# Per-head score matmuls on 32-row slices of the query and key tiles in the attention phase

A Trainium2 kernel in raw Bass, reviewed for correctness before it was run.

## The reference

~~~python
import numpy as np
import jax
import jax.numpy as jnp
def _softmax(x, axis=-1):
    return jax.nn.softmax(x, axis=axis)
def _gelu(x):
    return jax.nn.gelu(x, approximate=True)
def _silu(x):
    return jax.nn.silu(x)
def _sigmoid(x):
    return jax.nn.sigmoid(x)
def _layernorm(x, axis=-1, eps=1e-05):
    m = jnp.mean(x, axis=axis, keepdims=True)
    v = jnp.var(x, axis=axis, keepdims=True)
    return (x - m) / jnp.sqrt(v + eps)
def _scatter_add(tgt, idx, src, axis=0):
    return tgt.at[idx].add(src)
def _segment_sum(src, seg, n):
    return jax.ops.segment_sum(src, seg, n)
kernel_name = 'mk_lm_tower_d1_tok_ids2048_r4_9b2d18'
def setup_inputs(seed: int=0):
    np.random.seed(seed)
    _w = jnp.asarray
    def _rec_inputs():
        import jax
        import jax.numpy as jnp
        _rk = jax.random.key(seed)
        x = jax.random.randint(jax.random.fold_in(_rk, 1), (64, 128), 0, 127998, jnp.int32)
        return x
    x = _rec_inputs()
    def _L0_tok_setup():
        import jax, jax.numpy as jnp
        import numpy as np
        VOCAB, D_MODEL, RANK = (32000, 512, 16)
        B, S = (4, 1024)
        key = jax.random.key(seed)
        k1, k2, k3, k4 = jax.random.split(key, 4)
        x = jax.random.randint(k1, (B, S), 0, VOCAB, dtype=jnp.int64)
        base_weight = jax.random.normal(k2, (VOCAB, D_MODEL), dtype=jnp.float32) * 0.02
        lora_A = jax.random.normal(k3, (RANK, VOCAB), dtype=jnp.float32) * 0.02
        lora_B = jax.random.normal(k4, (D_MODEL, RANK), dtype=jnp.float32) * 0.02
        return {'x': x, 'base_weight': base_weight, 'lora_A': lora_A, 'lora_B': lora_B}
    _L0_tok_all = _L0_tok_setup()
    _L0_tok_in = {k: v for k, v in _L0_tok_all.items() if k in ('base_weight', 'lora_A', 'lora_B')}
    del _L0_tok_all
    def _L0_attn_setup():
        import jax, jax.numpy as jnp
        import numpy as np
        import math
        D_MODEL = 512
        N_HEADS = 16
        Q_PROJ = D_MODEL // 4
        KV_PROJ = D_MODEL // 4
        DH = D_MODEL // N_HEADS
        LN_EPS = 1e-05
        def _layernorm(x, gamma, beta):
            mu = jnp.mean(x, axis=-1, keepdims=True)
            var = jnp.var(x, axis=-1, keepdims=True)
            return (x - mu) * jax.lax.rsqrt(var + LN_EPS) * gamma + beta
        key = jax.random.key(seed)
        ks = jax.random.split(key, 7)
        B, S = (2, 512)
        x = jax.random.normal(ks[0], (B, S, D_MODEL), dtype=jnp.float32)
        W_dq = 0.01 * jax.random.normal(ks[1], (D_MODEL, Q_PROJ), dtype=jnp.float32)
        W_uq = 0.01 * jax.random.normal(ks[2], (Q_PROJ, D_MODEL), dtype=jnp.float32)
        W_dkv = 0.01 * jax.random.normal(ks[3], (D_MODEL, KV_PROJ), dtype=jnp.float32)
        W_ukv = 0.01 * jax.random.normal(ks[4], (KV_PROJ, 2 * D_MODEL), dtype=jnp.float32)
        W_o = 0.01 * jax.random.normal(ks[5], (D_MODEL, D_MODEL), dtype=jnp.float32)
        q_ln_g = jnp.ones((Q_PROJ,), jnp.float32)
        q_ln_b = jnp.zeros((Q_PROJ,), jnp.float32)
        kv_ln_g = jnp.ones((KV_PROJ,), jnp.float32)
        kv_ln_b = jnp.zeros((KV_PROJ,), jnp.float32)
        return {'x': x, 'W_dq': W_dq, 'W_uq': W_uq, 'q_ln_g': q_ln_g, 'q_ln_b': q_ln_b, 'W_dkv': W_dkv, 'W_ukv': W_ukv, 'kv_ln_g': kv_ln_g, 'kv_ln_b': kv_ln_b, 'W_o': W_o}
    _L0_attn_all = _L0_attn_setup()
    _L0_attn_in = {k: v for k, v in _L0_attn_all.items() if k in ('W_dq', 'W_uq', 'q_ln_g', 'q_ln_b', 'W_dkv', 'W_ukv', 'kv_ln_g', 'kv_ln_b', 'W_o')}
    del _L0_attn_all
    def _L0_ffn_setup():
        import jax, jax.numpy as jnp
        import numpy as np
        B, S, EMB = (4, 512, 512)
        LAT, HID = (128, 256)
        E, K = (16, 8)
        SCALE = 2.5
        def _w(key, shape, fan_in):
            return jax.random.normal(key, shape, jnp.float32) * fan_in ** (-0.5)
        def _sqrelu(x):
            return jnp.square(jax.nn.relu(x))
        key = jax.random.key(seed)
        ks = jax.random.split(key, 11)
        return {'x': jax.random.normal(ks[0], (B, S, EMB), jnp.float32), 'sw1': _w(ks[1], (HID, EMB), EMB), 'swg': _w(ks[2], (HID, EMB), EMB), 'sw2': _w(ks[3], (EMB, HID), HID), 'rw1': _w(ks[4], (E, HID, LAT), LAT), 'rwg': _w(ks[5], (E, HID, LAT), LAT), 'rw2': _w(ks[6], (E, LAT, HID), HID), 'Wg': _w(ks[7], (E, EMB), EMB), 'Wdown': _w(ks[8], (LAT, EMB), EMB), 'Wup': _w(ks[9], (EMB, LAT), LAT), 'biases': jnp.zeros((E,), jnp.float32)}
    _L0_ffn_all = _L0_ffn_setup()
    _L0_ffn_in = {k: v for k, v in _L0_ffn_all.items() if k in ('sw1', 'swg', 'sw2', 'rw1', 'rwg', 'rw2', 'Wg', 'Wdown', 'Wup', 'biases')}
    del _L0_ffn_all
    return {'x': x, 'L0_tok_base_weight': _L0_tok_in['base_weight'], 'L0_tok_lora_A': _L0_tok_in['lora_A'], 'L0_tok_lora_B': _L0_tok_in['lora_B'], 'L0_attn_W_dq': _L0_attn_in['W_dq'], 'L0_attn_W_uq': _L0_attn_in['W_uq'], 'L0_attn_q_ln_g': _L0_attn_in['q_ln_g'], 'L0_attn_q_ln_b': _L0_attn_in['q_ln_b'], 'L0_attn_W_dkv': _L0_attn_in['W_dkv'], 'L0_attn_W_ukv': _L0_attn_in['W_ukv'], 'L0_attn_kv_ln_g': _L0_attn_in['kv_ln_g'], 'L0_attn_kv_ln_b': _L0_attn_in['kv_ln_b'], 'L0_attn_W_o': _L0_attn_in['W_o'], 'L0_ffn_sw1': _L0_ffn_in['sw1'], 'L0_ffn_swg': _L0_ffn_in['swg'], 'L0_ffn_sw2': _L0_ffn_in['sw2'], 'L0_ffn_rw1': _L0_ffn_in['rw1'], 'L0_ffn_rwg': _L0_ffn_in['rwg'], 'L0_ffn_rw2': _L0_ffn_in['rw2'], 'L0_ffn_Wg': _L0_ffn_in['Wg'], 'L0_ffn_Wdown': _L0_ffn_in['Wdown'], 'L0_ffn_Wup': _L0_ffn_in['Wup'], 'L0_ffn_biases': _L0_ffn_in['biases']}
def reference(x, L0_tok_base_weight, L0_tok_lora_A, L0_tok_lora_B, L0_attn_W_dq, L0_attn_W_uq, L0_attn_q_ln_g, L0_attn_q_ln_b, L0_attn_W_dkv, L0_attn_W_ukv, L0_attn_kv_ln_g, L0_attn_kv_ln_b, L0_attn_W_o, L0_ffn_sw1, L0_ffn_swg, L0_ffn_sw2, L0_ffn_rw1, L0_ffn_rwg, L0_ffn_rw2, L0_ffn_Wg, L0_ffn_Wdown, L0_ffn_Wup, L0_ffn_biases):
    import jax
    import jax.numpy as jnp
    def _L0_tok_ref(x, base_weight, lora_A, lora_B):
        import jax, jax.numpy as jnp
        import numpy as np
        VOCAB, D_MODEL, RANK = (32000, 512, 16)
        B, S = (4, 1024)
        base_out = base_weight[x]
        ar = lora_A.T[x]
        lora_out = jnp.einsum('bsr,dr->bsd', ar, lora_B)
        return base_out + lora_out
    def _L0_attn_ref(x, W_dq, W_uq, q_ln_g, q_ln_b, W_dkv, W_ukv, kv_ln_g, kv_ln_b, W_o):
        import jax, jax.numpy as jnp
        import numpy as np
        import math
        D_MODEL = 512
        N_HEADS = 16
        Q_PROJ = D_MODEL // 4
        KV_PROJ = D_MODEL // 4
        DH = D_MODEL // N_HEADS
        LN_EPS = 1e-05
        def _layernorm(x, gamma, beta):
            mu = jnp.mean(x, axis=-1, keepdims=True)
            var = jnp.var(x, axis=-1, keepdims=True)
            return (x - mu) * jax.lax.rsqrt(var + LN_EPS) * gamma + beta
        B, S, D = x.shape
        H, dh = (N_HEADS, DH)
        cq = _layernorm(x @ W_dq, q_ln_g, q_ln_b)
        Q = cq @ W_uq
        ckv = _layernorm(x @ W_dkv, kv_ln_g, kv_ln_b)
        KV = ckv @ W_ukv
        K, V = (KV[..., :D], KV[..., D:])
        q = Q.reshape(B, S, H, dh).transpose(0, 2, 1, 3)
        k = K.reshape(B, S, H, dh).transpose(0, 2, 1, 3)
        v = V.reshape(B, S, H, dh).transpose(0, 2, 1, 3)
        scores = jnp.einsum('bhqd,bhkd->bhqk', q, k) / math.sqrt(float(dh))
        causal = jnp.tril(jnp.ones((S, S), dtype=bool))
        scores = jnp.where(causal, scores, -jnp.inf)
        attn = jax.nn.softmax(scores, axis=-1)
        o = jnp.einsum('bhqk,bhkd->bhqd', attn, v)
        o = o.transpose(0, 2, 1, 3).reshape(B, S, D)
        return o @ W_o.T
    def _L0_ffn_ref(x, sw1, swg, sw2, rw1, rwg, rw2, Wg, Wdown, Wup, biases):
        import jax, jax.numpy as jnp
        import numpy as np
        B, S, EMB = (4, 512, 512)
        LAT, HID = (128, 256)
        E, K = (16, 8)
        SCALE = 2.5
        def _w(key, shape, fan_in):
            return jax.random.normal(key, shape, jnp.float32) * fan_in ** (-0.5)
        def _sqrelu(x):
            return jnp.square(jax.nn.relu(x))
        b, s, d = x.shape
        x2 = x.reshape(-1, d)
        shared = x2 @ sw1.T * _sqrelu(x2 @ swg.T) @ sw2.T
        xl = x2 @ Wdown.T
        probas = jax.nn.sigmoid(x2 @ Wg.T)
        _, idx = jax.lax.top_k(probas + biases, K)
        p = jnp.take_along_axis(probas, idx, axis=-1)
        p = p / p.sum(-1, keepdims=True) * SCALE
        T = x2.shape[0]
        w_dense = jnp.zeros((T, E), x2.dtype).at[jnp.arange(T)[:, None], idx].add(p)
        acc = jnp.zeros_like(xl)
        for e in range(E):
            ye = xl @ rw1[e].T * _sqrelu(xl @ rwg[e].T) @ rw2[e].T
            acc = acc + w_dense[:, e:e + 1] * ye
        out = shared + acc @ Wup.T
        return out.reshape(b, s, d)
    h = _L0_tok_ref(x, L0_tok_base_weight, L0_tok_lora_A, L0_tok_lora_B)
    h = h + _L0_attn_ref(_layernorm(h, axis=-1), L0_attn_W_dq, L0_attn_W_uq, L0_attn_q_ln_g, L0_attn_q_ln_b, L0_attn_W_dkv, L0_attn_W_ukv, L0_attn_kv_ln_g, L0_attn_kv_ln_b, L0_attn_W_o)
    h = h + _L0_ffn_ref(_layernorm(h, axis=-1), L0_ffn_sw1, L0_ffn_swg, L0_ffn_sw2, L0_ffn_rw1, L0_ffn_rwg, L0_ffn_rw2, L0_ffn_Wg, L0_ffn_Wdown, L0_ffn_Wup, L0_ffn_biases)
    return h
_drawn_inputs = setup_inputs
def setup_inputs(seed=0):
    import zlib
    import numpy as np
    out = dict(_drawn_inputs(seed))
    spreads = {'L0_attn_q_ln_g': (1.0, 0.6),
     'L0_attn_q_ln_b': (0.0, 0.8),
     'L0_attn_kv_ln_g': (1.0, 0.2),
     'L0_attn_kv_ln_b': (0.0, 0.1),
     'L0_ffn_biases': (0.0, 0.1)}
    factors = {'L0_attn_W_dq': 3.629, 'L0_attn_W_uq': 3.798}
    for name, (base, spread) in spreads.items():
        noise = np.random.default_rng([zlib.crc32(name.encode()), seed]).standard_normal(out[name].shape)
        drawn = base * np.exp(spread * noise) if base else spread * noise
        out[name] = jnp.asarray(drawn.astype(out[name].dtype))
    for name, factor in factors.items():
        out[name] = (out[name] * factor).astype(out[name].dtype)
    return out
~~~

## The kernel before

This version passed the check below.

Parts that the change does not touch are left out, as marked.

~~~python
import concourse.bass as bass
from concourse import mybir
from contextlib import ExitStack
F32 = mybir.dt.float32
F32R = mybir.dt.float32r
BF16 = mybir.dt.bfloat16
I32 = mybir.dt.int32
ALU = mybir.AluOpType
ACT = mybir.ActivationFunctionType
AX = mybir.AxisListType
P = 128
D = 512
DC = D // P
VOCAB, RANK = 32000, 16
HEADS = 16
DH = D // HEADS
HPC = P // DH
SEQS = 64
TILES = 4
TOK = TILES * P
GROUPS = SEQS // TILES
EPS = 1e-5
RSQRT_MAGIC = 0x5F3759DF
NEWTON_OPS = 4 + 3 * 4
MASKED = -1e30
W_DQKV = 0
W_UQ = W_DQKV + DC * 256
W_UK = W_UQ + D
W_UV = W_UK + D
W_O = W_UV + D
W_ATTN = W_O + DC * D
W_PIECES = (slice(0, W_UQ), slice(W_UQ, W_O), slice(W_O, W_ATTN))
# ... lines 33 to 60 left out
SLOTS = TILES * DC
INV_LAG, NORM_LAG, T_LAG, PV_LAG = 1, 1, 2, 4
MIDWAY = {0: (("q", 1), ("art", 0)), 1: (("v", 0), ("q", 3)), 2: (("q", 2), ("k", 1)),
          3: (("v", 1), ("h", 3)), 5: (("v", 2),), 6: (("out", 0),), 9: (("out", 3),), 12: (("wd", 0),),
          13: (("wd", 1),), 15: (("q", 0),)}
END = {0: (("h", 0),), 1: (("art", 1), ("h", 1)), 2: (("h", 2),), 3: (("k", 2),), 4: (("v", 3),),
       6: (("k", 3),), 7: (("out", 1),), 8: (("out", 2), ("xt", 0)), 9: (("ct", 0), ("ct", 1)),
       10: (("xt", 1), ("xt", 2)), 12: (("xt", 3),), 13: (("k", 0),)}
FRONT = ("art", "h", "xt", "wd")
STATS_AT, NORM_AT, C_NORM_AT, SPLIT_AT = (3, 5), 8, 4, 14
C_SEED_AT = 0
O_HI_AT = {2: 2, 4: 3, 10: 0, 13: 1}
O_LO_AT = {3: 2, 4: 3, 10: 0, 15: 1}
GATHER_AT, RSTD_AT, C_RSTD_AT = 10, 6, 1
INVERT_FIRST = (0, 4, 5, 6, 8, 9, 10, 13, 14, 15)
ON_DVE = (("art", 1), ("q", 0), ("q", 2), ("v", 0))
K_ON_DVE = (1, 3, 1, 3)
DRAINS = 2
ACT_AHEAD = (("art", 0), ("k", 1), ("q", 1), ("q", 3), ("v", 1))
DVE_AHEAD = ()
ACT_BEHIND = (("k", 3),)
DVE_BEHIND = (("k", 0), ("k", 2), ("k", 3), ("xt", 1), ("xt", 2))
# ... lines 83 to 109 left out
def attention_phase(nc, table, tok, lora_b, w_attn, ln, h2):
    with ExitStack() as ctx:
        def sb(name, shape, dt):
            return ctx.enter_context(nc.sbuf_tensor(name, shape, dt))
        def pb(name, shape, dt):
            return ctx.enter_context(nc.psum_tensor(name, shape, dt))
        def sem(name):
            return ctx.enter_context(nc.semaphore(name))
        ident = sb("ident", [P, P], F32)
        ident_r = sb("ident_r", [P, P], F32R)
        ident_b = sb("ident_b", [P, P], BF16)
        mask = sb("mask", [P, HPC, P], BF16)
        gains = sb("gains", [P, 4], F32)
        w_hi = sb("w_hi", [P, W_ATTN], F32R)
# ... lines 124 to 147 left out
        cT_lo = sb("cT_lo", [P, 2, TOK], F32R)
        qT = sb("qT", [P, DC, TOK], F32)
        k_diag = sb("k_diag", [P, DC, TILES, HPC, P], F32)
        raw = k_diag[:, :, :, :, :].rearrange("p a b c d -> p (a b c d)")[:, 0:W_ATTN]
        v = sb("v", [P, TILES, D], F32)
        probs = sb("probs", [P, 4, HPC, P], F32)
        nmax = sb("nmax", [P, 4, HPC], F32)
        total = sb("total", [P, 4, HPC], F32)
        inv = sb("inv", [P, 4, HPC], F32)
        pT = sb("pT", [P, 2, HPC * P], F32)
        oT_hi = sb("oT_hi", [P, DC, TOK], F32R)
        oT_lo = sb("oT_lo", [P, DC, TOK], F32R)
        ps_s = pb("ps_s", [P, 2, HPC, P], F32)
        ps_t = pb("ps_t", [P, 2, HPC * P], F32)
        ps_o = pb("ps_o", [P, 2, TOK], F32)
        work = pb("work", [P, 2, 512], F32)
# ... lines 164 to 190 left out
        c_done = sem("c_done")
        scores_full = sem("scores_full")
        max_done = sem("max_done")
        exp_done = sem("exp_done")
# ... lines 195 to 204 left out
        dve_passed = sem("dve_passed")
        pool_passed = sem("pool_passed")
        sp_passed = sem("sp_passed")
        block = ctx.enter_context(nc.Block())
        def full(engine, n, part, i):
            bank, before = place(n, part, i)
            engine.wait_ge(work_full[bank], before + 1)
        def empty(engine, n, part, i):
            bank, before = place(n, part, i)
            at_least(engine, work_free[bank], DRAINS * before)
        def drained(engine, n, part, i):
            bank, before = place(n, part, i)
            engine.wait_ge(work_free[bank], DRAINS * (before + 1))
        def half_drained(engine, n, part, i):
            bank, before = place(n, part, i)
            engine.wait_ge(work_free[bank], DRAINS * before + 1)
        def bank_of(n, part, i):
            return work[:, place(n, part, i)[0], :]
        def was_read(instruction, n, part, i, drains=DRAINS):
            instruction.then_inc(work_free[place(n, part, i)[0]], drains)
        def slots_of(n):
            return range(0 if any(is_turn(n, k) for k in (-2, -1, GROUPS)) else SLOTS)
        def has_slot(n, slot):
            if slot < 0:
                return not any(is_turn(n, k) for k in (-2, -1, 0))
            return slot in slots_of(n)
        @block.sync
        def _(sp):
            sp.dma_start(tok_raw[:, :], tok).then_inc(tok_loaded, 16)
            for r in range(3):
                sp.dma_start(lora_raw[r * RANK:(r + 1) * RANK, :], lora_b).then_inc(lora_loaded, 16)
            sp.dma_start(gains[:, :], ln).then_inc(loaded, 16)
            for i, cols in enumerate(W_PIECES):
                sp.dma_start(raw[:, cols], w_attn[:, cols]).then_inc(w_loaded[i], 16)
            sp.wait_ge(lora_split, 2)
            sp.dma_start(lora_hi[RANK:2 * RANK, :].bitcast(F32),
                         lora_lo[RANK:2 * RANK, :].bitcast(F32)).then_inc(lora_placed, 16)
            def turn(n):
                for i in range(TILES + 1):
                    if i < TILES and has_part(n, "out", i):
                        bank, before = place(n, "out", i)
                        wait_alone(sp, work_free[bank], DRAINS * (before + 1), sp_passed)
                        sp.dma_start(h2[bass.ds((n - 1) * TOK + i * P, P), :],
                                     res[:, i, :]).then_inc(stored[i], 16)
                    t = i - 1
                    if t < 0:
                        continue
                    if slots_of(n):
                        wait_alone(sp, stored[t], 16 * n, sp_passed)
                        wait_alone(sp, res_kept[t], 16 * (n + 1), sp_passed)
                        sp.dma_start(res[:, t, :],
                                     h2[bass.ds(n * TOK + t * P, P), :]).then_inc(res_loaded[t], 16)
                    if has_part(n, "h", 0):
                        bank, before = place(n, "h", t)
                        wait_alone(sp, work_free[bank], DRAINS * (before + 1), sp_passed)
                        sp.dma_start(h2[bass.ds((n + 2) * TOK + t * P, P), :],
                                     h[:, t, :]).then_inc(res_kept[t], 16)
            for n in (-2, -1, 0):
                turn(n)
            with sp.Fori(1, GROUPS - 2) as n:
                turn(n)
            for n in range(GROUPS - 2, GROUPS + 1):
                turn(n)
            for t in range(TILES):
                sp.wait_ge(stored[t], 16 * GROUPS)
        @block.gpsimd
        def _(pool):
            pool.memset(ident[:, :], 0.0).then_inc(consts, 1)
            pool.memset(mask[:, :, :], 0.0).then_inc(consts, 1)
            pool.wait_ge(consts, 2)
            pool.affine_select(out=ident[:, :], in_=ident[:, :], compare_op=ALU.not_equal, fill=1.0,
                               base=0, pattern=[[-1, P]], channel_multiplier=1).then_inc(ident_done, 1)
            pool.affine_select(out=mask[:, :, :], in_=mask[:, :, :], compare_op=ALU.is_ge, fill=MASKED,
                               base=0, pattern=[[0, HPC], [-1, P]],
                               channel_multiplier=1).then_inc(ident_done, 1)
            pool.wait_ge(tok_step, 4)
            def gather(g):
                pool.tensor_copy(tok_now[:, :], tok_fix[:, bass.ds(g * TILES, TILES)]).then_inc(tok_picked, 1)
                wait_alone(pool, tok_picked, g + 1, pool_passed)
                for t in range(TILES):
                    pool.indirect_dma_start(
                        out=gath[:, t, :], out_offset=None, in_=table,
                        in_offset=bass.IndirectOffsetOnAxis(ap=tok_now[:, t:t + 1], axis=0),
                    ).then_inc(gathered[t], 16)
            def wait_gathered(g):
                for t in range(TILES):
                    pool.wait_ge(gathered[t], 16 * (g + 1))
            def newton_of(base, n):
                rsqrt_steps(pool, newton, base, nw[:, 1, 0:n], nw[:, 3, 0:n], nw[:, 4, 0:n],
                            pool_passed)
            def normalise_probs(n, s):
                pool.wait_ge(inv_done, SLOTS * n + s + 1)
                pool.tensor_tensor(probs[:, s % 4, :, :], probs[:, s % 4, :, :],
                                   inv[:, s % 4, :].rearrange("p (h o) -> p h o", o=1).to_broadcast([P, HPC, P]),
                                   ALU.mult).then_inc(probs_done, 1)
            def turn(n):
                for step in range(SLOTS):
                    if has_slot(n, step - NORM_LAG):
                        normalise_probs(n, step - NORM_LAG)
                    if step == GATHER_AT and has_part(n, "h", 0) and not is_turn(n, GROUPS - 3):
                        wait_gathered(n + 2)
                        drained(pool, n, "h", TILES - 1)
                        gather(n + 3)
                        if is_turn(n, -2):
                            pool.wait_ge(w_lo_done, len(W_PIECES))
                            pool.memset(k_diag[:, :, :, :, :], 0.0).then_inc(k_zeroed, 1)
                    if step == RSTD_AT and has_part(n, "h", 0):
                        newton_of(2 * NEWTON_OPS * (n + 2), TILES)
                    if step == C_RSTD_AT and has_part(n, "ct", 0):
                        newton_of(2 * NEWTON_OPS * (n + 1) + NEWTON_OPS, 2 * TILES)
            gather(0)
            for n in (-2, -1, 0):
                turn(n)
            with pool.Fori(1, GROUPS - 3) as n:
                turn(n)
            for n in range(GROUPS - 3, GROUPS + 1):
                turn(n)
        @block.tensor
        def _(pe):
            def split_matmul(out, lhs, rhs, first, last):
                (a_hi, a_lo), (b_hi, b_lo) = lhs, rhs
                pe.matmul(out, a_hi, b_hi, start=first, stop=False)
                pe.matmul(out, a_hi, b_lo, start=False, stop=False)
                return pe.matmul(out, a_lo, b_hi, start=False, stop=last)
            def wts(col, n):
                return w_hi[:, col:col + n], w_lo[:, col:col + n]
            def pair(hi, lo, i, lo_, hi_):
                return hi[:, i, lo_:hi_], lo[:, i, lo_:hi_]
            def ar_turn(n, j):
                if j == 0:
                    pe.wait_ge(ar_split, 3 * (n + 3))
                bank = bank_of(n, "art", j)
                for t in (2 * j, 2 * j + 1):
                    mm = pe.transpose(bank[:, (t % 2) * P:(t % 2 + 1) * P].bitcast(F32R),
                                      ar[:, t, :], ident_r[:, :])
                return mm
            def embed(n, t):
                if t % 2 == 0:
                    drained(pe, n, "art", t // 2)
                if is_turn(n, -2) and t == 0:
                    pe.wait_ge(lora_placed, 16)
                return pe.matmul(bank_of(n, "h", t), arT[:, t * P:(t + 1) * P], lora_hi[:, :],
                                 start=True, stop=True)
            def x_turn(n, t):
                pe.wait_ge(xn_done, TILES * (n + 2) + t + 1)
                bank = bank_of(n, "xt", t)
                for m in range(DC):
                    mm = pe.transpose(bank[:, m * P:(m + 1) * P], xn[:, t, m * P:(m + 1) * P],
                                      ident[:, :])
                return mm
            def down(n, j):
                bank = bank_of(n, "wd", j)
                if is_turn(n, -2) and j == 0:
                    pe.wait_ge(w_lo_done, 1)
                for t in (2 * j, 2 * j + 1):
                    drained(pe, n, "xt", t)
                    for m in range(DC):
                        mm = split_matmul(bank[:, (t % 2) * 256:(t % 2 + 1) * 256],
                                          pair(xT_hi, xT_lo, m, t * P, (t + 1) * P),
                                          wts(W_DQKV + m * 256, 256), m == 0, m == DC - 1)
                return mm
            def c_turn(n, j):
                pe.wait_ge(c_done, n + 2)
                bank = bank_of(n, "ct", j)
                for t in range(TILES):
                    mm = pe.transpose(bank[:, t * P:(t + 1) * P], c[:, t, j * P:(j + 1) * P],
                                      ident[:, :])
                return mm
            def up(n, part, i):
                if is_turn(n, -1):
                    pe.wait_ge(w_lo_done, 2)
                elif is_turn(n, 0) and part == "v":
                    pe.wait_ge(w_lo_done, len(W_PIECES))
                if i == 0 and part != "v":
                    pe.wait_ge(cT_lo_done, 2 * (n + 1) + (1 if part == "q" else 2))
                if part == "v":
                    a, b = pair(cT_hi, cT_lo, 1, i * P, (i + 1) * P), wts(W_UV, D)
                else:
                    a = wts((W_UQ if part == "q" else W_UK) + i * P, P)
                    b = pair(cT_hi, cT_lo, int(part == "k"), 0, TOK)
                return split_matmul(bank_of(n, part, i), a, b, True, True)
            def out_proj(n, t):
                pe.wait_ge(oT_lo_done, DC * n)
                for m in range(DC):
                    mm = split_matmul(bank_of(n, "out", t), pair(oT_hi, oT_lo, m, t * P, (t + 1) * P),
                                      wts(W_O + m * D, D), m == 0, m == DC - 1)
                return mm
            def scores(n, s):
                m, t = divmod(s, TILES)
                if t == 0:
                    drained(pe, n - (m == 0), "q", m)
                    drained(pe, n - (m == 0), "k", m)
                at_least(pe, exp_done, SLOTS * n + s - 1)
                pe.matmul(ps_s[:, s % 2, :, :], ident_b[:, :], mask[:, :, :], start=True, stop=False,
                          skip_group_check=True)
                pe.matmul(ps_s[:, s % 2, :, :], qT[:, m, t * P:(t + 1) * P], k_diag[:, m, t, :, :],
                          start=False, stop=True, skip_group_check=True).then_inc(scores_full, 1)
            def probs_turn(n, s):
                pe.wait_ge(probs_done, SLOTS * n + s + 1)
                at_least(pe, pT_done, SLOTS * n + s - 1)
                for j in range(HPC):
                    mm = pe.transpose(ps_t[:, s % 2, j * P:(j + 1) * P], probs[:, s % 4, j, :], ident[:, :])
                mm.then_inc(pT_full, 1)
            def heads_out(n, s):
                m, t = divmod(s, TILES)
                if m == 0:
                    drained(pe, n, "v", t)
                if t == 0:
                    at_least(pe, oT_lo_done, DC * n + m - 1)
                pe.wait_ge(pT_done, SLOTS * n + s + 1)
                for j in range(HPC):
                    f = (m % DC) * P + j * DH
                    mm = pe.matmul(ps_o[j * DH:(j + 1) * DH, m % 2, t * P:(t + 1) * P],
                                   v[:, t, f:f + DH], pT[:, s % 2, j * P:(j + 1) * P],
                                   start=True, stop=True)
                mm.then_inc(o_full, 1)
            def work_on(n, uses):
                for part, i in uses:
                    if has_part(n, part, i):
                        empty(pe, n, part, i)
                        if part == "art":
                            mm = ar_turn(n, i)
                        elif part == "h":
                            mm = embed(n, i)
                        elif part == "xt":
                            mm = x_turn(n, i)
                        elif part == "wd":
                            mm = down(n, i)
                        elif part == "ct":
                            mm = c_turn(n, i)
                        elif part == "out":
                            mm = out_proj(n, i)
                        else:
                            mm = up(n, part, i)
                        mm.then_inc(work_full[place(n, part, i)[0]], 1)
            def turn(n):
                for step in range(SLOTS):
                    if step > 0 and has_slot(n, step):
                        scores(n, step)
                    work_on(n, MIDWAY.get(step, ()))
                    if has_slot(n, step - T_LAG):
                        probs_turn(n, step - T_LAG)
                    if has_slot(n, step - PV_LAG):
                        heads_out(n, step - PV_LAG)
                    if step == 0 and has_slot(n, 0):
                        scores(n, 0)
                    work_on(n, END.get(step, ()))
            pe.wait_ge(ident_conv, 2)
            for n in (-2, -1, 0):
                turn(n)
            with pe.Fori(1, GROUPS - 2) as n:
                turn(n)
            for n in range(GROUPS - 2, GROUPS + 1):
                turn(n)
        @block.scalar
        def _(act):
            def ar_copy(n, j):
                was_read(act.activation(arT[:, 2 * j * P:(2 * j + 2) * P],
                                        bank_of(n, "art", j)[0:3 * RANK, 0:2 * P], ACT.Copy), n, "art", j)
            def x_hi(n, t):
                act.activation(xT_hi[:, :, t * P:(t + 1) * P],
                               bank_of(n, "xt", t).rearrange("p (m k) -> p m k", m=DC),
                               ACT.Copy).then_inc(xT_hi_done, 1)
            def c_hi(n, j):
                if j == 0:
                    full(act, n, "ct", j)
                else:
                    half_drained(act, n, "ct", j)
                was_read(act.activation(cT_hi[:, j, :], bank_of(n, "ct", j), ACT.Identity,
                                        scale=gains[:, 2 * j:2 * j + 1],
                                        bias=gains[:, 2 * j + 1:2 * j + 2]), n, "ct", j, 1)
            def c_copy(n, j):
                was_read(act.activation(c[:, 2 * j:2 * j + 2, :].rearrange("p t k -> p (t k)"),
                                        bank_of(n, "wd", j), ACT.Copy), n, "wd", j)
            def q_copy(n, i):
                was_read(act.activation(qT[:, i, :], bank_of(n, "q", i), ACT.Copy, scale=DH ** -0.5),
                         n, "q", i)
            def k_copy(n, i):
                if is_turn(n, -1):
                    act.wait_ge(k_zeroed, 1)
                for j in range(K_ON_DVE[i], HPC):
                    op = act.activation(k_diag[j * DH:(j + 1) * DH, i, :, j, :],
                                        bank_of(n, "k", i)[j * DH:(j + 1) * DH, :].rearrange("p (t k) -> p t k", t=TILES),
                                        ACT.Copy)
                was_read(op, n, "k", i, 1)
            def v_copy(n, t):
                was_read(act.activation(v[:, t, :], bank_of(n, "v", t), ACT.Copy), n, "v", t)
            def exps(n, s):
                act.wait_ge(max_done, SLOTS * n + s + 1)
                at_least(act, pT_full, SLOTS * n + s - 3)
                for j in range(HPC):
                    e = act.activation(probs[:, s % 4, j, :], ps_s[:, s % 2, j, :], ACT.Exp,
                                       bias=nmax[:, s % 4, j:j + 1], accum_out=total[:, s % 4, j:j + 1])
                e.then_inc(exp_done, 1)
            def pT_copy(n, s):
                act.wait_ge(pT_full, SLOTS * n + s + 1)
                at_least(act, o_full, SLOTS * n + s - 1)
                act.activation(pT[:, s % 2, :], ps_t[:, s % 2, :], ACT.Copy).then_inc(pT_done, 1)
            def o_hi(n, m):
                if m == 0 and has_part(n, "out", TILES - 1):
                    full(act, n, "out", TILES - 1)
                act.wait_ge(o_full, SLOTS * (n - (m >= 2)) + TILES * (m + 1))
                act.activation(oT_hi[:, m, :], ps_o[:, m % 2, :], ACT.Copy).then_inc(oT_hi_done, 1)
            def read_work(n, uses):
                for part, i in uses:
                    if part == "ct" and has_part(n, part, i):
                        c_hi(n, i)
                    elif (has_part(n, part, i) and part in ("art", "xt", "wd", "q", "k", "v")
                          and (part, i) not in ON_DVE):
                        full(act, n, part, i)
                        if part == "art":
                            ar_copy(n, i)
                        elif part == "xt":
                            x_hi(n, i)
                        elif part == "wd":
                            c_copy(n, i)
                        elif part == "q":
                            q_copy(n, i)
                        elif part == "k":
                            k_copy(n, i)
                        else:
                            v_copy(n, i)
            def turn(n):
                for step in range(SLOTS):
                    if step > 0 or not is_turn(n, -2):
                        read_work(n - (step == 0), end_of(step - 1, ACT_BEHIND, False))
                    read_work(n, midway_of(step, ACT_AHEAD, True))
                    if step in O_HI_AT and has_slot(n, 0 if O_HI_AT[step] < 2 else -1):
                        o_hi(n, O_HI_AT[step])
                    if has_slot(n, step):
                        exps(n, step)
                    if step > 0 or not is_turn(n, -2):
                        read_work(n - (step == 0), end_of(step - 1, ACT_BEHIND, True))
                    read_work(n, midway_of(step, ACT_AHEAD, False))
                    if has_slot(n, step - T_LAG):
                        pT_copy(n, step - T_LAG)
            for i, cols in enumerate(W_PIECES):
                act.wait_ge(w_loaded[i], 16)
                act.activation(w_hi[:, cols], raw[:, cols], ACT.Copy).then_inc(w_hi_done, 1)
            act.wait_ge(loaded, 16)
            for n in (-2, -1, 0):
                turn(n)
            with act.Fori(1, GROUPS - 2) as n:
                turn(n)
            for n in range(GROUPS - 2, GROUPS + 1):
                turn(n)
        @block.vector
        def _(dve):
            def split_weights(i):
                cols = W_PIECES[i]
                dve.wait_ge(w_hi_done, i + 1)
                dve.tensor_tensor(w_lo[:, cols], raw[:, cols], w_hi[:, cols].bitcast(F32),
                                  ALU.subtract).then_inc(w_lo_done, 1)
            def split_ar(g):
                for t in range(TILES):
                    dve.wait_ge(gathered[t], 16 * (g + 1))
                dve.tensor_copy(ar[:, :, 0:RANK], gath[:, :, D:D + RANK]).then_inc(ar_split, 1)
                dve.tensor_copy(ar[:, :, RANK:2 * RANK], gath[:, :, D:D + RANK]).then_inc(ar_split, 1)
                dve.wait_ge(ar_split, 3 * g + 1)
                dve.tensor_tensor(ar[:, :, 2 * RANK:3 * RANK], gath[:, :, D:D + RANK],
                                  ar[:, :, 0:RANK].bitcast(F32), ALU.subtract).then_inc(ar_split, 1)
            def h_add(n, t):
                full(dve, n, "h", t)
                at_least(dve, res_kept[t], 16 * (n + 2))
                was_read(dve.tensor_tensor(h[:, t, :], gath[:, t, 0:D], bank_of(n, "h", t), ALU.add),
                         n, "h", t)
            def h_stat(n, t):
                drained(dve, n, "h", t)
                dve.bn_stats(stats[:, t, :], h[:, t, :]).then_inc(h_stats, 1)
            def h_moment(g):
                for t in range(TILES):
                    wait_alone(dve, h_stats, TILES * g + t + 1, dve_passed)
                    dve.bn_aggr(moments[:, t, :], stats[:, t, :]).then_inc(h_moments, 1)
            def seed_of(base, var, n):
                rsqrt_seed(dve, newton, base, var, nw[:, 0, 0:n], nw[:, 1, 0:n],
                           nw[:, 2, 0:n].bitcast(I32), nw[:, 4, 0:n])
            def h_seed(g):
                dve.wait_ge(h_moments, TILES * (g + 1))
                seed_of(2 * NEWTON_OPS * g, moments[:, :, 1], TILES)
            def c_seed(g):
                dve.wait_ge(c_moments, 2 * TILES * (g + 1))
                seed_of(2 * NEWTON_OPS * g + NEWTON_OPS, cmoments[:, :, 1], 2 * TILES)
            def normalise(g):
                dve.wait_ge(newton, 2 * NEWTON_OPS * g + NEWTON_OPS)
                for t in range(TILES):
                    dve.tensor_scalar(xn[:, t, :], h[:, t, :], moments[:, t, 0:1], nw[:, 4, t:t + 1],
                                      ALU.subtract, ALU.mult).then_inc(xn_done, 1)
            def x_lo(n, t):
                dve.wait_ge(xT_hi_done, TILES * (n + 2) + t + 1)
                was_read(dve.tensor_tensor(xT_lo[:, :, t * P:(t + 1) * P],
                                           bank_of(n, "xt", t).rearrange("p (m k) -> p m k", m=DC),
                                           xT_hi[:, :, t * P:(t + 1) * P].bitcast(F32),
# ... lines 597 to 625 left out
            def q_copy(n, i):
                was_read(dve.tensor_scalar(qT[:, i, :], bank_of(n, "q", i), DH ** -0.5, None, ALU.mult),
                         n, "q", i)
            def ar_copy(n, j):
                was_read(dve.tensor_copy(arT[:, 2 * j * P:(2 * j + 2) * P],
                                         bank_of(n, "art", j)[0:3 * RANK, 0:2 * P]), n, "art", j)
            def k_copy(n, i):
# ... lines 633 to 635 left out
                for j in range(K_ON_DVE[i]):
                    op = dve.tensor_copy(k_diag[j * DH:(j + 1) * DH, i, :, j, :],
                                         bank_of(n, "k", i)[j * DH:(j + 1) * DH, :].rearrange("p (t k) -> p t k", t=TILES))
                was_read(op, n, "k", i, 1)
            def add_out(n, t):
# ... lines 641 to 644 left out
            def row_max(g, s):
                dve.wait_ge(scores_full, SLOTS * g + s + 1)
                dve.tensor_reduce(nmax[:, s % 4, :], ps_s[:, s % 2, :, :], AX.X, ALU.max,
                                  negate=True).then_inc(max_done, 1)
            def invert_total(n, s):
                dve.wait_ge(exp_done, SLOTS * n + s + 1)
# ... lines 651 to 678 left out
            def turn(n):
                front, rows = has_part(n, "h", 0), has_part(n, "ct", 0)
                for step in range(SLOTS):
                    if step in INVERT_FIRST and has_slot(n, step - INV_LAG):
                        invert_total(n, step - INV_LAG)
                    if step > 0 or not is_turn(n, -2):
                        read_work(n - (step == 0), end_of(step - 1, DVE_BEHIND, False))
                    read_work(n, midway_of(step, DVE_AHEAD, True))
                    if has_slot(n, step):
                        row_max(n, step)
                    if step > 0 or not is_turn(n, -2):
                        read_work(n - (step == 0), end_of(step - 1, DVE_BEHIND, True))
                    if rows and ("ct", 1) in END.get(step - 1, ()):
                        c_lo(n, 0)
                        c_lo(n, 1)
                    read_work(n, midway_of(step, DVE_AHEAD, False))
                    if rows and ("ct", 1) in MIDWAY.get(step, ()):
                        c_lo(n, 0)
# ... lines 697 to 746 left out
LAT, HID, EXPERTS, TOP = 128, 256, 16, 8
HC = HID // P
ROUTE_SCALE = 2.5
TAKEN = -1e30
F_DOWN = 0
F_S1 = F_DOWN + DC * LAT
F_SG = F_S1 + DC * HID
F_S2 = F_SG + DC * HID
F_UP = F_S2 + HC * D
F_EXP = F_UP + D
E_COLS = 2 * HID + HC * LAT
W_FFN = F_EXP + EXPERTS * E_COLS
PIECE = 1024
PIECES = W_FFN // PIECE
EARLY_PIECES = PIECES // 2
V_XT, V_LOGITS, V_XL, V_LT, V_WT, V_OUT = 0, 4, 5, 6, 7, 8
TURN_USES = 12
FIRST_USES = 8
UNITS = 2 * EXPERTS
ALL_UNITS = UNITS + HC
Y_LAG = 3
T_SLOTS = 4
U_BANKS = 3
F_STATS, F_MOMENTS, F_SEED, F_RSTD, F_SHIFT, F_XN, F_XT = (
    (3, 5, 7, 9), 10, 11, (12, 13, 14), 15, (17, 18, 19, 20), (20, 23, 26, 29))
F_SPLIT = range(2, 2 + 2 * (PIECES - EARLY_PIECES), 2)
def ffn_phase(nc, h2, w_ffn, w_gate, biases, w_rows, out):
    with ExitStack() as ctx:
        def sb(name, shape, dt):
            return ctx.enter_context(nc.sbuf_tensor(name, shape, dt))
        def pb(name, shape, dt):
            return ctx.enter_context(nc.psum_tensor(name, shape, dt))
        def sem(name):
            return ctx.enter_context(nc.semaphore(name))
# ... lines 781 to 853 left out
        ROUTE_OPS = 2 + 2 * TILES + 5
# ... lines 855 to 901 left out
        def _(sp):
# ... lines 903 to 939 left out
            def group(g, more):
# ... lines 941 to 956 left out
                store(g)
            group(0, True)
            with sp.Fori(1, GROUPS - 1) as g:
                group(g, True)
            group(GROUPS - 1, False)
            sp.wait_ge(out_stored, 16 * TILES * GROUPS)
        @block.gpsimd
# ... lines 964 to 979 left out
        def _(pe):
            def split_matmul(o, lhs, rhs, first, last):
                (a_hi, a_lo), (b_hi, b_lo) = lhs, rhs
                pe.matmul(o, a_hi, b_hi, start=first, stop=False)
                pe.matmul(o, a_hi, b_lo, start=False, stop=False)
                return pe.matmul(o, a_lo, b_hi, start=False, stop=last)
            def wts(col, n):
                return f_hi[:, col:col + n], f_lo[:, col:col + n]
# ... lines 988 to 1038 left out
            def first_products(g, n):
# ... lines 1040 to 1042 left out
                split_matmul(ps_g[:, (HC + n) % 2, :], wts(F_EXP + e * E_COLS + HID + j * P, P),
                             xl, True, True).then_inc(g_full, 1)
                u_left(pe, g, HC + n)
                split_matmul(ps_u[:, u_bank(HC + n), :], wts(F_EXP + e * E_COLS + j * P, P),
                             xl, True, True).then_inc(u_full, 1)
            def second_product(g, n):
                e, j = divmod(n, HC)
# ... lines 1050 to 1055 left out
            def output(g, half, i):
# ... lines 1057 to 1060 left out
                for j in range(HC):
                    split_matmul(work[:, k % 2, :],
                                 (sh_hi[:, j, i * P:(i + 1) * P], sh_lo[:, j, i * P:(i + 1) * P]),
                                 wts(F_S2 + j * D, D), j == 0, False)
                split_matmul(work[:, k % 2, :], (acc_hi[:, i * P:(i + 1) * P], acc_lo[:, i * P:(i + 1) * P]),
                             wts(F_UP, D), False, True).then_inc(work_full[k % 2], 1)
            def group(g, more):
                half = front_half(g + 1)
# ... lines 1069 to 1104 left out
            weights_turn(0, 0)
            group(0, True)
            with pe.Fori(1, GROUPS - 1) as g:
                group(g, True)
            group(GROUPS - 1, False)
        @block.scalar
        def _(act):
# ... lines 1112 to 1212 left out
            hidden_hi(0, 0)
            group(0, True)
            with act.Fori(1, GROUPS - 1) as g:
                group(g, True)
            group(GROUPS - 1, False)
        @block.vector
        def _(dve):
# ... lines 1220 to 1371 left out
            split(7)
            group(0, True)
            with dve.Fori(1, GROUPS - 1) as g:
                group(g, True)
            group(GROUPS - 1, False)
_F = "L0_ffn_"
_A = "L0_attn_"
def _chunks(w):
    return w.reshape(w.shape[0] // P, P, w.shape[1]).transpose(1, 0, 2).reshape(P, -1)
def build(nc, table, tok, lora_b, w_attn, ln, w_ffn, w_gate, biases, out):
    h2 = nc.dram_tensor("h2", [GROUPS * TOK, D], F32, kind="Internal").ap()
    attention_phase(nc, table, tok, lora_b, w_attn, ln, h2)
    w_rows = nc.dram_tensor("w_rows", [GROUPS * EXPERTS, TOK], F32, kind="Internal").ap()
    ffn_phase(nc, h2, w_ffn, w_gate, biases, w_rows, out)
def kernel(**inputs):
# ... lines 1387 to 1406 left out
    }
    nc = bacc.Bacc("TRN2", target_bir_lowering=False, num_devices=1)
    arrays, args = {}, []
    for name, array in laid_out.items():
        array = np.ascontiguousarray(array)
        arrays["in_" + name] = array
        args.append(nc.dram_tensor("in_" + name, array.shape, mybir.dt.from_np(array.dtype),
                                   kind="ExternalInput").ap())
    out = nc.dram_tensor("out_0", (SEQS * P, D), F32, kind="ExternalOutput").ap()
# ... lines 1416 to 1419 left out
~~~

## The change

The score step multiplied a full 128-row query chunk by a block-diagonal key tile, so three quarters of the contraction was against zeros. The new version issues one matmul per head. Each contracts only that head's 32 feature rows and writes that head's 128 columns of the score bank on top of the causal mask already placed there. The four small products use separate row strips of the array, so they can overlap, and the semaphore protocol around the step stays as it was.

~~~diff
--- before.py
+++ after.py
@@ -396,10 +396,13 @@
                     drained(pe, n - (m == 0), "k", m)
                 at_least(pe, exp_done, SLOTS * n + s - 1)
                 pe.matmul(ps_s[:, s % 2, :, :], ident_b[:, :], mask[:, :, :], start=True, stop=False,
                           skip_group_check=True)
-                pe.matmul(ps_s[:, s % 2, :, :], qT[:, m, t * P:(t + 1) * P], k_diag[:, m, t, :, :],
-                          start=False, stop=True, skip_group_check=True).then_inc(scores_full, 1)
+                for j in range(HPC):
+                    mm = pe.matmul(ps_s[:, s % 2, j, :], qT[j * DH:(j + 1) * DH, m, t * P:(t + 1) * P],
+                                   k_diag[j * DH:(j + 1) * DH, m, t, j, :],
+                                   start=False, stop=True, skip_group_check=True)
+                mm.then_inc(scores_full, 1)
             def probs_turn(n, s):
                 pe.wait_ge(probs_done, SLOTS * n + s + 1)
                 at_least(pe, pT_done, SLOTS * n + s - 1)
                 for j in range(HPC):
~~~

## The check

The check is the build for the chip, then a run in the instruction-level simulator with its race detector on. The run must end, and the outputs must be finite and agree with the reference within bounds. The ways it can end:

A. it passes
B. a data race: two accesses to the same memory (SBUF, PSUM or DRAM) that nothing orders, a PSUM bank conflict among them
C. a semaphore race: a wait that different increments can meet, or an increment or clear that is not ordered with a wait and can change what the wait sees
D. deadlock or hang: instructions wait on each other for ever, whether the build finds the cycle, the simulator stops, or the run times out
E. NaN or inf turns up in an output or on the way
F. wrong values: finite, but they differ from the reference by more than the check allows
G. a read of memory that was never written or still holds another tile's data, or an access out of bounds
H. the build refuses the kernel: no space, an operand or instruction that the hardware rules do not allow, or a check of the builder such as low-precision accumulation
I. the chip stops the program with an error

## The review, before the run

**Row strips sharing one bank (highest risk).** For each slot, `lhsT` is `qT[j * DH:(j + 1) * DH, m, ...]` and `rhs` is `k_diag[j * DH:(j + 1) * DH, m, t, j, :]`. Head j starts at partition 32j with K = 32, so the four matmuls occupy row tiles 0, 32, 64 and 96.

The output `ps_s[:, s % 2, j, :]` covers all 128 partitions. `ps_s` is `[P, 2, HPC, P]` in fp32, so one `s % 2` half is 4 × 128 × 4 B = 2 KiB, exactly one bank. All four products therefore write the same bank and the same four quadrants, at columns 0–127, 128–255, 256–383 and 384–511.

No wait stands between them. Matmuls on different row groups start a few nanoseconds apart and run together. The Trainium skill's page "PSUM — Partial Sum Buffer" says that different row tiles may not access one bank at the same time and that software must synchronise them. It reports a collision error from four fp32 columns per matmul upward; here each has 128. Disjoint columns do not help, because the conflict is by bank × quadrant.

In-order issue and completion do not close this, since the writes overlap in time.

The other groups of four PE instructions differ:
- `heads_out` contracts all 128 rows and sends head j to output partitions 32j–32j+31. Those are column tiles in different quadrants, which may share a bank.
- `probs_turn` uses full-height transposes.
- The old score product used all 128 rows.

This is the only visible place where distinct row tiles meet in one bank.

**Written-bits.** The mask matmul has `start=True` over all 512 columns and all four quadrants. It clears the bank's bits, then sets every one. Each head matmul has `start=False`, so it adds to its own mask columns, and no later `start` clears the bank. Safe apart from the overlap.

**Semaphores.** `scores_full` still rises once per slot, on the j = 3 matmul. `row_max` waits for `SLOTS * g + s + 1`, with SLOTS = 16, so the counts match over all 16 groups. PE matmuls finish in program order, so one increment on the last is sound; `probs_turn` and `heads_out` already rely on that.

**Bank reuse.** `at_least(pe, exp_done, SLOTS * n + s - 1)` makes slot s wait for the exponentials of slot s−2, which follow that slot's `row_max`. Readers of the same `ps_s` half are finished before the mask matmul rewrites it. Unchanged and safe.

**Operand readiness.** `drained(pe, ..., "q", m)` and `drained(pe, ..., "k", m)` cover both drains of k. The new reads are a subset of the old ones, and the diagonal blocks are written by the `k_copy` functions. No uninitialised read, and no new overlap with a k or q writer.

**Layout and shapes.** Each product is [32,128] by [32,128] into [128 queries, 128 keys]. Both operands start at the same partition, 32j. Start 96 is a legal row-tile position according to the Trainium skill's page "TensorE: Matmul & The Clock Gate". Both operands are fp32, and N = 128.

**Numerics.** The removed terms were exact zeros in the off-diagonal blocks of `k_diag`. Scores match the previous version up to summation order, and `-1e30` masking still arrives through the bf16 mask matmul.

**Deadlock.** No wait is added or removed and no count moves.

The place deserving the least trust is the new `for j in range(HPC)` loop: four concurrent row tiles aimed at one bank. The remaining doubt is whether the race detector checks PE against PE. If it trusts PE program order alone, everything else here passes.

A 34%, B 51%, C 1%, D 1%, E 1%, F 4%, G 1%, H 5%, I 2%.

Forecast: B

## The result

The version failed with a data race.

~~~text
PsumBankConflict: PSUM bank conflict (core 0): PE WRITE(ps_s) and the earlier PE WRITE(ps_s) both use PSUM bank 0, partitions 0-31, and nothing orders them: the earlier instruction is PE instruction #165 and engine PE is only synchronized with PE instructions through #158. PSUM collision: two Tensor Engine matmuls from different row tiles (stationary operands at SBUF partitions 0 and 32, tiling mode 32x128) write the same PSUM bank quadrant (partitions 0-127 and 0-127) without ordering. The PE array runs different row tiles of one tiling mode concurrently; on trn2 this is NRT error 1004 (PSUM_COLLISION) at 4 or more fp32 columns per matmul and silently wrong sums at 1-2 columns. Order the two with a semaphore wait, or put them on different banks. (neuron-cc's scheduler fences such pairs, in a pass concourse does not run; Tile serializes the accesses to each PSUM bank.)
Prior Instruction I-1237 :  PE Matmult out=[dt.float32@ps_s_set:[[1024, 128], [1, 128]]] in=[dt.float32@k_diag_set:[[8192, 32], [1, 128]], dt.float32@qT_set:[[2048, 32], [1, 128]]] start_tensor_calc=False stop_tensor_calc=True tile_size=(32, 128) tile_position=(0, 0) 
Current Instruction I-1238 :  PE Matmult out=[dt.float32@ps_s_set+128:[[1024, 128], [1, 128]]] in=[dt.float32@k_diag_set+262272:[[8192, 32], [1, 128]], dt.float32@qT_set+65536:[[2048, 32], [1, 128]]] start_tensor_calc=False stop_tensor_calc=True tile_size=(32, 128) tile_position=(32, 0) 
~~~

## Why

The fault is the new loop in `scores`:

`for j in range(HPC):`
`mm = pe.matmul(ps_s[:, s % 2, j, :], qT[j * DH:(j + 1) * DH, m, t * P:(t + 1) * P],`
`k_diag[j * DH:(j + 1) * DH, m, t, j, :],`

With DH = 32, the operands of head j start at SBUF partition 32j and span 32 rows. The four products therefore sit in row tiles 0, 32, 64 and 96. The output slice names all 128 partitions, so each product writes all four quadrants.

`ps_s` is `[P, 2, HPC, P]` in fp32. One `s % 2` half is 4 × 128 × 4 = 2048 bytes, which is one bank. Head 1 lies 128 columns after head 0 in that same bank.

The tool's addresses show this pair. A row of `qT` has 4 × 512 = 2048 elements, and the second instruction reads `qT_set+65536`, which is 32 × 2048: partition 32, m = 0, t = 0. A row of `k_diag` has 8192 elements, and `k_diag_set+262272` is 32 × 8192 + 128: partition 32, m = 0, t = 0, j = 1. The earlier instruction has zero offsets, so it is j = 0 of the same slot. The slot is s = 0, which gives bank 0 as the message says. The message does not name the turn n.

Every wait in `scores` comes before the mask matmul, and none lies between the head products. The tool reports that PE is synchronised with itself only through #158, while the earlier product is #165. Program order on PE is not accepted as ordering between different row tiles of one tiling mode, because the array runs those concurrently. The check stops at the first pair. The other pairs of row tiles in the slot have the same form but were not reported.

The version before issued one product over all 128 rows, which is a single row tile. It passed.

No repair is shown. The smallest one the evidence supports is to put back the single matmul (the diff has no other part, so this gives back the version that passed):

```
pe.matmul(ps_s[:, s % 2, :, :], qT[:, m, t * P:(t + 1) * P], k_diag[:, m, t, :, :],
          start=False, stop=True, skip_group_check=True).then_inc(scores_full, 1)
```

This removes the distinct row tiles, so it is a cure and does not merely silence the check.

The tool offers two other ways. Separate banks do not fit as the tensors stand: `ps_s`, `ps_t`, `ps_o` and `work` take 2 banks each, which is all 8. A semaphore increment on each head product, with a PE wait before the next, would order them (not run), but it gives up the overlap that the split was for.

The `.then_inc(scores_full, 1)` on the last product, the mask matmul with `start=True`, and the `drained` waits have no part in the reported conflict.

The evidence does not settle whether the values would have matched with ordering added, or whether a later check would have objected to something else. No timing of either form is shown.

## On a chip

Yes, it would do harm: the tool message gives NRT error 1004 on trn2 at four or more fp32 columns per matmul, and each product here writes 128. The Trainium skill's page "PSUM — Partial Sum Buffer" reports the same measurement for two TensorE writes from different row tiles of one tiling mode into one bank and quadrant. This version itself was not run on a chip.

## The review in hindsight

The review was right. The deciding step was to work out both sides of each product: operands at partitions 32j with K = 32, against an output over all 128 partitions of a half that is "exactly one bank". It then refused the usual excuse with "In-order issue and completion do not close this, since the writes overlap in time". The tool's `tile_position=(0, 0)` and `tile_position=(32, 0)` confirm the row tiles, and its "write the same PSUM bank quadrant (partitions 0-127 and 0-127)" confirms the outputs.

The comparison with `heads_out` also held up. That loop splits the output partitions and keeps the contraction full, so its four products land in different quadrants.

The stated doubt was whether the detector compares PE with PE, and it is the doubt the review names beside its 34% on A. The message answers it: the detector does so for different row tiles. The review gave no ordering argument for the mask matmul against the first head product. The tool reported no conflict for that pair before it stopped.

## What to carry to other kernels

When a matmul is split along its contraction into 32-row slices, list for each piece the start partition of the operands and the bank and quadrants of the output. Pieces at different start partitions are different row tiles that can run concurrently, so where their outputs share a bank and quadrant they need different banks, or a semaphore wait or an explicit drain between them; disjoint columns of one bank are not enough. A split by output partitions is a different case, since column tiles in different quadrants may share a bank. PE program order makes one increment on the last matmul sound, but it does not keep row tiles out of each other's bank.
